# A change to a kernel

A Trainium2 kernel in raw Bass. Each change is traced through the code before it is run; then its result is given, and at the end why.

## The inputs

From the reference program:

~~~python
kernel_name = 'mk_decoder_preln_d1_seqx_r4_0e5453'
~~~

The reference program's inputs, by name, type and shape:

~~~text
x: float32 [8, 512, 256]
ctx_1024: float32 [8, 512, 256]
L0_attn_W_A: float32 [16, 256]
L0_attn_W_V: float32 [256, 256]
L0_attn_W_O: float32 [256, 256]
L0_attn_b_O: float32 [256]
L0_xattn_WK: float32 [256, 256]
L0_xattn_WV: float32 [256, 256]
L0_xattn_WQ: float32 [256, 256]
L0_ffn_router_w: float32 [256, 16]
L0_ffn_wg_r: float32 [16, 256, 64]
L0_ffn_wu_r: float32 [16, 256, 64]
L0_ffn_wd_r: float32 [16, 64, 256]
L0_ffn_wg_s: float32 [2, 256, 128]
L0_ffn_wu_s: float32 [2, 256, 128]
L0_ffn_wd_s: float32 [2, 128, 256]
~~~

## The kernel

This version passes the check below. Parts that the changes do not touch are left out, as marked.

~~~python
from contextlib import ExitStack
import concourse.bass as bass
from concourse import mybir
P = 128
ALU = mybir.AluOpType
ACT = mybir.ActivationFunctionType
AX = mybir.AxisListType
F32 = mybir.dt.float32
F16 = mybir.dt.float16
BF16 = mybir.dt.bfloat16
U32 = mybir.dt.uint32
I32 = mybir.dt.int32
B, S, E = 8, 512, 256
H, D = 16, 16
NE, MR = 16, 64
C = S // P
K2 = E // P
# ... lines 18 to 20 left out
PAD = P
ZROW = PAD + S
# ... lines 23 to 26 left out
X_H = 256.0
X_W = 64.0
X_Z = 4096.0
X_V = 16.0
X_MIX = 64.0
X_QK = 1024.0
X_Q = 256.0
# ... lines 34 to 41 stand in the diff
CONTEXT_AT = {5: (4, (0, 1)), 6: (4, (2, 3)), 7: (5, (0, 1)), 8: (5, (2,))}
CONTEXT_BEFORE = {3: (3, (2,)), 4: (3, (3,))}
SAME_PAIR = {5: 2, 6: 4, 7: 6}
CONTEXT_IN = {2: 6, 3: 7}
# ... lines 46 to 48 left out
    def __init__(self, sem, per_round, before=0):
        self.sem, self.per_round, self.before = sem, per_round, before
    def at(self, n, count):
        return n * self.per_round + (count + self.before)
class Banks:
# ... lines 54 to 58 left out
        self.ready, self.taken = Signal(ready, n, n), Signal(taken, n, n)
    def bank(self, use):
        return self.banks[self.order.index(use) % 2]
    def is_ready(self, it, use):
        return self.ready.at(it, self.order.index(use) + 1)
    def was_ready(self, it, use):
        return self.ready.at(it, self.order.index(use) + 1 - len(self.order))
    def is_taken(self, it, use):
        return self.taken.at(it, self.order.index(use) + 1)
    def is_free(self, it, use):
        return self.taken.at(it, self.order.index(use) - 1)
    def reach(self, eng, signal, it, use=None):
        key = (id(eng), signal is self.ready)
        at = self.reached.get(key, 0)
        to = len(self.order) if use is None else self.order.index(use)
        if to > at:
            eng.wait_ge(signal.sem, signal.at(it, at))
            eng.sem_inc(signal.sem, to - at)
        self.reached[key] = 0 if use is None else to + 1
    def fill(self, pe, it, use):
        self.reach(pe, self.ready, it, use)
        pe.wait_ge(self.taken.sem, self.is_free(it, use))
    def take(self, dve, it, use):
        self.reach(dve, self.taken, it, use)
    def begin(self, eng, signal, use):
        eng.sem_inc(signal.sem, self.order.index(use))
        self.reached[(id(eng), signal is self.ready)] = self.order.index(use)
def three_passes(pe, out, stationary, moving, start, stop, **kw):
    pe.matmul(out, stationary[0], moving[0], start=start, stop=False, **kw)
    pe.matmul(out, stationary[0], moving[1], start=False, stop=False, **kw)
    return pe.matmul(out, stationary[1], moving[0], start=False, stop=stop, **kw)
def decoder_layer(nc, x, xr, ctxT, wa, wv, wo, bo, wq, wk, wvx, rw, gu_s, wd_s, gu_r, wd_r, out):
    with ExitStack() as ctx:
        def sb(name, shape, dt=F32):
            return ctx.enter_context(nc.sbuf_tensor(name, shape, dt))
        def bank(name, shape=(P, 512), dt=F32):
            return ctx.enter_context(nc.psum_tensor(name, list(shape), dt))
        def sem(name):
            return ctx.enter_context(nc.semaphore(name))
        def sig(name, per_batch, before=0):
            return Signal(sem(name), per_batch, before)
# ... lines 100 to 110 left out
        ident = sb("ident", [P, P])
# ... lines 112 to 119 left out
        x_bo = sb("x_bo", [P, C, E])
        h1p = sb("h1p", [P, 2, K2, C, P], F16)
        h1T = sb("h1T", [P, 2, K2, S], F16)
        z_nmax = sb("z_nmax", [H, 1])
        z_bias = sb("z_bias", [H, 1])
        z_exp = sb("z_exp", [H, S])
        z_sum = sb("z_sum", [H, 1])
        z_rsum = sb("z_rsum", [H, 1])
        z_scaled = sb("z_scaled", [H, 1])
        z_parts = sb("z_parts", [H, 2, S], F16)
        toep = sb("toep", [P, 2, H, S], F16)
        val = sb("val", [P, 2, C, E], F16)
        cT_in = sb("cT_in", [P, K2, S])
        cT = sb("cT", [P, 2, K2, S], F16)
        mix = sb("mix", [P, K2, 2, C, P], F16)
        mixT_by_k = sb("mixT", [P, K2, 2, S], F16)
        mixT = mixT_by_k[:].rearrange("p k a s -> p a k s")
        vx = sb("vx", [P, 2, C, E], F16)
        qT = sb("qT", [P, 2, K2, S], F16)
        x_res = sb("x_res", [P, C, E])
        h2 = sb("h2", [P, C, E])
        h2T = sb("h2T", [P, 2, K2, S], F16)
        s_nmax = sb("s_nmax", [P, C])
        s_bias = sb("s_bias", [P, C])
        s_sum = sb("s_sum", [P, C])
# ... lines 145 to 151 stand in the diff
        logit = sb("logit", [P, C, NE])
        top = sb("top", [P, C, 8])
        top_i = sb("top_i", [P, C, 8], U32)
        top_f = sb("top_f", [P, C, 2])
# ... lines 156 to 167 left out
        combT = sb("combT", [NE, S])
        gated = sb("gated", [P, SLOTS, S])
        mid = sb("mid", [P, 2, SLOTS, S], F16)
# ... lines 171 to 176 left out
        loads = [
# ... lines 178 to 185 left out
            ("wd_s", wd_s, w_d[:, :, 0:NSH], NSH, E),
            ("gu_r", gu_r, w_gu[:, :, :, NS:NS + NR], K2, NR),
            ("wd_r", wd_r, w_d[:, :, NSH:MID], PAIRS, E),
# ... lines 189 to 192 left out
        pieces = [(n, slice(None), slice(None)) for n in range(names.index("gu_r"))]
        pieces += [(names.index("gu_r"), slice(k, k + 1), slice(at, at + NR // 2))
                   for k in range(K2) for at in range(0, NR, NR // 2)]
        pieces += [(names.index("wd_r"), slice(at, at + PAIRS // 2), slice(None)) for at in range(0, PAIRS, PAIRS // 2)]
        borrowed = {"gu_s": (x_out, 0), "wd_s": (h3, 0), "wo": (h3, 2), "wvx": (x_res, 0)}
        stage = sb("stage", [P, sum(k * n for name, _, _, k, n in loads if name not in borrowed)])
        staged, at = {}, 0
        for name, _, _, k, n in loads:
            if name in borrowed:
                buffer, c = borrowed[name]
                flat = buffer[:, c:c + k * n // E].rearrange("p c e -> p (c e)")
# ... lines 204 to 206 left out
            staged[name] = flat.rearrange("p (k n) -> p k n", k=k)
        comb_rows = stage[:, 0:PAIRS * S].rearrange("p (q s) -> p q s", q=PAIRS)
        cT_ins = 4 * [cT_in[:], mid[:].rearrange("p a j s -> p (a j s)").bitcast(F32)[:, 0:K2 * S]
                  .rearrange("p (k s) -> p k s", k=K2)]
# ... lines 211 to 217 stand in the diff
                          q_v[1].rearrange("p (a c e) -> p a c e", a=2, c=C)))
        pairs += [pairs[2], pairs[4], pairs[4]]
        pairs[4] = (x_out[:].rearrange("p c e -> p (c e)").bitcast(F16).rearrange("p (a k s) -> p a k s", a=2, k=K2),
                    pairs[4][0].rearrange("p a k s -> p (a k s)").rearrange("p (a c e) -> p a c e", a=2, c=C))
        turned = Banks(TURNED, [bank(f"turned{k}") for k in range(2)], sem("turned_ready"), sem("turned_taken"))
        score = Banks(SCORE, [bank(f"score{k}") for k in range(2)], sem("score_ready"), sem("score_taken"))
        rows = Banks(ROWS, [bank(f"rows{k}") for k in range(2)], sem("rows_ready"), sem("rows_taken"))
        wide = bank("wide", [P, 2, 512])
        comb_dram = nc.dram_tensor("comb_scratch", [NE, S], F32, kind="Internal").ap()
        q_dram = nc.dram_tensor("q_scratch", [B, P, 2 * K2 * S], F16, kind="Internal").ap()
        v_dram = nc.dram_tensor("v_scratch", [B, P, 2 * C * E], F16, kind="Internal").ap()
        z_dram = nc.dram_tensor("z_scratch", [B, 2 * H, ZROW], F16, kind="Internal").ap()
# ... lines 230 to 239 left out
        held = {eng.engine: sem(f"held_{n}") for n, eng in (("dve", nc.vector), ("pool", nc.gpsimd), ("sp", nc.sync))}
        x_loaded = sig("x_loaded", 16)
        xb_loaded = sig("xb_loaded", 16)
        c_loaded = [sem(f"c_loaded{n}") for n in range(B)]
# ... lines 244 to 250 stand in the diff
        aggr_done = [sig(f"aggr_done{n}", 2 if n == 2 else 1) for n in range(3)]
        eps_added = [sig(f"eps_added{n}", 2 if n == 2 else 1) for n in range(3)]
        rstd_done = [sig(f"rstd_done{n}", 2 if n == 2 else 1) for n in range(3)]
# ... lines 254 to 280 left out
        mix_split = sig("mix_split", 2)
        mixT_moved = [sig(f"mixT_moved{g}", 16) for g in range(K2)]
        row_max = sig("row_max", C)
# ... lines 284 to 290 stand in the diff
        top_found = sig("top_found", 1)
        shifted = sig("shifted", 2)
        l_exped = sig("l_exped", 2)
# ... lines 294 to 303 left out
        def hold(eng, signal, value):
            eng.wait_ge(signal.sem, value)
            eng.sem_inc(held[eng.engine], 1)
        def backwards(row):
            return row.rearrange("p (c t) -> p c t", t=P)[:, :, ::-1]
        def parts(t, *index):
            return [t[(slice(None), a, *index)] for a in range(2)]
# ... lines 311 to 322 left out
        def gate_slot(j, late):
            if late and j >= NSH:
                return toep_flat[:, 0:PAIRS * 2 * S].bitcast(F32)[:, (j - NSH) * S:(j - NSH + 1) * S]
            return gated[:, j % SLOTS]
        def mid_slot(j, half, late):
            if late and j >= NSH:
# ... lines 329 to 334 stand in the diff
            return (pairs[n][1][:, half, 2 * (u - K2):2 * (u - K2) + 2].rearrange("p c e -> p (c e)"), X_VX / X_W)
        block = ctx.enter_context(nc.Block())
        @block.sync
        def _(sp):
            def load_x(b, turned_in=None):
                if turned_in is not None:
                    sp.wait_ge(turned.ready.sem, turned.is_ready(turned_in, "h1.1"))
# ... lines 342 to 347 left out
                some = slice(2, C) if first else slice(0, C)
                sp.dma_start(x_in[:, some], rows_of[:, some]).then_inc(x_loaded.sem, 16)
            def load_residual(b):
                if not isinstance(b, int) or b > 0:
                    sp.wait_ge(rows.taken.sem, rows.is_taken(b, "o2"))
                sp.dma_start(x_bo[:], x[b].rearrange("(c p) e -> p c e", p=P)).then_inc(xb_loaded.sem, 16)
            def move_mix(b):
                for g in range(K2):
# ... lines 356 to 361 stand in the diff
                sp.dma_start(h1T[:].rearrange("p a k (c s) -> p (a k c) s", s=P),
                             h1p[:].rearrange("p a k c e -> p (a k c e)"), transpose=True).then_inc(h1T_moved.sem, 16)
            def load_context(n):
                if n >= 2:
                    sp.wait_ge(c_split.sem, c_split.at(n - 2 if n < B - 1 else n - 1, K2))
                sp.dma_start(cT_ins[n], ctxT[n].rearrange("(k p) s -> p k s", p=P)).then_inc(c_loaded[n], 16)
            def store_context(n):
                sp.wait_ge(ctx_taken.sem, ctx_taken.at(n, UNITS))
                for dram, buf, inner in ((q_dram, pairs[n][0], "p a k s -> p (a k s)"),
                                         (v_dram, pairs[n][1], "p a c e -> p (a c e)")):
                    sp.dma_start(dram[n], buf.rearrange(inner)).then_inc(ctx_stored[n], 16)
            def fetch_context(it, b):
                if isinstance(b, int):
                    sp.wait_ge(ctx_stored[b], 32)
                sp.wait_ge(turned.ready.sem, turned.is_ready(it, "p3"))
                sp.dma_start(qT[:].rearrange("p a k s -> p (a k s)"), q_dram[b]).then_inc(ctx_loaded.sem, 16)
                sp.dma_start(vx[:].rearrange("p a c e -> p (a c e)"), v_dram[b]).then_inc(ctx_loaded.sem, 16)
            def spread_comb(it, b):
                sp.wait_ge(turned.taken.sem, turned.is_taken(it, "combT"))
                sp.dma_start(comb_dram, combT[:]).then_inc(comb_stored.sem, 16)
                sp.wait_ge(comb_stored.sem, comb_stored.at(b, 16))
                for at in range(0, PAIRS, PAIRS // 2):
                    for g in range(2):
                        rows_of = bass.AP(comb_dram.tensor, comb_dram.offset + (2 * at + g) * S,
# ... lines 386 to 395 left out
            def load_weights(n):
                name, src, _, _, _ = loads[n]
                sp.dma_start(staged[name], src.rearrange("(k p) n -> p k n", p=P)).then_inc(w_loaded[n], 16)
# ... lines 399 to 402 left out
            for n, name in enumerate(names[:-1]):
# ... lines 404 to 410 left out
                if name == "wo":
# ... lines 412 to 414 left out
                    load_context(1)
            def iteration(it, f, m, d, n, c=None):
                if m and d:
                    move_mix(it - 1)
                if f and m and not d:
                    load_context(4)
                    load_x(it + 1, 0)
                    store_context(1)
                    load_context(5)
                if f:
                    sp.wait_ge(z_split.sem, z_split.at(it, 1))
                    sp.dma_start(z_dram[it, :, PAD:ZROW].rearrange("(a h) s -> h a s", a=2),
# ... lines 427 to 435 left out
                if f:
                    sp.wait_ge(z_stored.sem, z_stored.at(it, 16))
                    if not m:
# ... lines 439 to 451 stand in the diff
                    load_context(2)
                if f and not d:
                    load_residual(it)
                if f and not m:
                    load_context(3)
# ... lines 457 to 470 stand in the diff
                    move_h1(it + 1)
                if d:
                    sp.wait_ge(y_taken.sem, y_taken.at(it - 2, 2))
# ... lines 474 to 480 left out
        def _(pool):
            pool.memset(zeros16[:], 0.0).then_inc(const_made, 1)
            pool.memset(ident[:], 0.0).then_inc(const_made, 1)
# ... lines 484 to 487 left out
            pool.affine_select(out=ident[:], in_=ident[:], compare_op=ALU.not_equal, fill=1.0, base=0,
                               pattern=[[-1, P]], channel_multiplier=1).then_inc(const_made, 1)
            pool.affine_select(out=future[:], in_=future[:], compare_op=ALU.is_ge, fill=NEG, base=0,
# ... lines 491 to 493 left out
            pool.tensor_copy(ident16[:], ident[:]).then_inc(const_made, 1)
            pool.sem_inc(x_kept.sem, 1)
            pool.sem_inc(mid_split.sem, MID)
            def reciprocal_deviation(b, n, half=0):
                some = slice(2 * half, 2 * half + 2) if n == 2 else slice(0, C)
                hold(pool, aggr_done[n], aggr_done[n].at(b, half + 1))
                pool.tensor_scalar(var_eps[n][:, some], mean_var[n][:, some, 1], EPS, X_H ** -2, ALU.add,
                                   ALU.mult).then_inc(eps_added[n].sem, 1)
# ... lines 502 to 504 left out
            def make_shift(b):
                pool.tensor_scalar(minus_mean[:, 2:C], mean_var[1][:, 2:C, 0], -1.0, None,
                                   ALU.mult).then_inc(mean_turned.sem, 1)
                pool.wait_ge(mean_turned.sem, mean_turned.at(b, 1))
                pool.wait_ge(rstd_done[1].sem, rstd_done[1].at(b, 1))
                pool.tensor_tensor(shift[:, 2:C], minus_mean[:, 2:C], rstd[1][:, 2:C], ALU.mult).then_inc(shift_made.sem, 1)
            def part_mid(b, j, late=False):
                pool.wait_ge(mid_hi.sem, mid_hi.at(b, j + 1))
                pool.tensor_tensor(mid_slot(j, 1, late), gate_slot(j, late), mid_slot(j, 0, late),
                                   ALU.subtract).then_inc(mid_split.sem, 1)
# ... lines 515 to 523 left out
            def part_context_columns(n):
                for k in range(K2):
                    pool.wait_ge(c_hi.sem, c_hi.at(n, k + 1))
                    pool.tensor_tensor(cTs[n % 2][:, 1, k], cT_ins[n][:, k], cTs[n % 2][:, 0, k],
                                       ALU.subtract).then_inc(c_split.sem, 1)
# ... lines 529 to 557 left out
            for half in range(2):
# ... lines 559 to 562 left out
                pool.tensor_scalar(var_eps[0][:, some], mean_var[0][:, some, 1], EPS, X_H ** -2, ALU.add,
                                   ALU.mult).then_inc(eps, 1)
# ... lines 565 to 569 left out
        def _(act):
            act.sem_inc(y_stored.sem, 16)
            def part_weights(some):
                for i in some:
# ... lines 574 to 576 left out
                    act.activation(dst[:, 0, k, at], staged[name][:, k, at], ACT.Copy, scale=X_W).then_inc(w_hi, 1)
            def part_product():
                for k in range(K2):
                    act.wait_ge(qk_product, k + 1)
                    act.activation(w_qk[:, 0, k], wide[:, k, 0:E], ACT.Copy,
                                   scale=X_QK / (X_W * X_W * 16)).then_inc(qk_hi, 1)
            def part_turned(it, b, dst, hi, use):
                for k in range(K2):
                    act.wait_ge(turned.ready.sem, turned.is_ready(it, f"{use}.{k}"))
                    act.activation(dst[:, 0, k], turned.bank(f"{use}.{k}")[:], ACT.Copy).then_inc(hi.sem, 1)
            def part_h1(b):
# ... lines 588 to 590 left out
                act.activation(h1p[:, 0].rearrange("p k c e -> p c k e"), x_in[:].rearrange("p c (k e) -> p c k e", k=K2),
                               ACT.Copy).then_inc(h1p_hi.sem, 1)
            def normalise_last(b, it):
                act.wait_ge(shift_made.sem, shift_made.at(b, 1))
                act.wait_ge(turned.ready.sem, turned.was_ready(it, "h2.1"))
                for c in (2, 3):
                    last = act.activation(h2[:, c], x_res[:, c], ACT.Identity, bias=shift[:, c:c + 1],
                                          scale=rstd[1][:, c:c + 1])
                last.then_inc(h2_normed.sem, 1)
            def take_first_mix(g):
                act.wait_ge(mix_ready.sem, mix_ready.at(0, g + 1))
                act.activation(h2[:, :, P * g:P * g + P], wide[:, g].rearrange("p (c e) -> p c e", c=C), ACT.Copy,
                               scale=X_MIX / (X_Z * X_V)).then_inc(mix_taken, 1)
            def take_mix(b, g):
                act.wait_ge(mix_ready.sem, mix_ready.at(b, g + 1))
                act.activation(mix[:, g, 0].rearrange("p c e -> p (c e)"), wide[:, g], ACT.Copy,
                               scale=X_MIX / (X_Z * X_V)).then_inc(mix_hi.sem, 1)
            def part_values(it, b, c):
                act.wait_ge(rows.ready.sem, rows.is_ready(it, f"v{c}"))
                act.activation(val[:, 0, c:c + 2].rearrange("p c e -> p (c e)"), rows.bank(f"v{c}")[:], ACT.Copy,
                               scale=X_V / (X_H * X_W)).then_inc(val_hi.sem, 1)
            def part_context_columns(n):
# ... lines 613 to 615 left out
                for k in range(K2):
                    act.activation(cTs[n % 2][:, 0, k], cT_ins[n][:, k], ACT.Copy).then_inc(c_hi.sem, 1)
            def part_context(n, units):
                if n in SAME_PAIR and 0 in units:
                    act.wait_ge(ctx_stored[SAME_PAIR[n]], 32)
                for u in units:
                    act.wait_ge(ctx_ready.sem, ctx_ready.at(n, u + 1))
                    dst, scale = context_unit(n, u, 0)
                    act.activation(dst, wide[:, u % 2], ACT.Copy, scale=scale).then_inc(ctx_hi.sem, 1)
            def exp_scores(it, b, c):
                act.wait_ge(score_maxed.sem, score_maxed.at(b, c + 1))
# ... lines 627 to 637 stand in the diff
                act.wait_ge(score.ready.sem, score.is_ready(it, f"g{j}"))
                act.activation(gate_slot(j, late), score.bank(f"g{j}")[:], ACT.Tanh,
                               scale=0.5 / (X_H * X_W)).then_inc(tanh_done.sem, 1)
            def part_mid(b, j, late=False):
                act.wait_ge(gated_done.sem, gated_done.at(b, j + 1))
                act.activation(mid_slot(j, 0, late), gate_slot(j, late), ACT.Copy).then_inc(mid_hi.sem, 1)
# ... lines 644 to 647 left out
            def finish(it, b):
# ... lines 649 to 654 left out
                for j in range(AHEAD, MID):
                    tanh(it, b, j, late=True)
                    if j == AHEAD:
# ... lines 658 to 660 left out
            def part_z(b):
                if not isinstance(b, int) or b > 0:
                    act.wait_ge(z_stored.sem, z_stored.at(b, 0))
                act.wait_ge(score.taken.sem, score.is_taken(b, "z"))
                act.activation(z_parts[:, 0], z_exp[:], ACT.Copy, scale=z_rsum[:]).then_inc(z_hi.sem, 1)
            def keep_x(b):
                act.wait_ge(h_ready[2].sem, h_ready[2].at(b, 2))
                act.wait_ge(y_stored.sem, y_stored.at(b, 0))
                act.activation(x_out[:], x_res[:], ACT.Copy).then_inc(x_kept.sem, 1)
            def z_powers(b):
                act.wait_ge(z_maxed.sem, z_maxed.at(b, 2))
                act.activation(z_exp[:], backwards(score.bank("z")[0:H, :]), ACT.Exp, bias=z_bias[:],
                               scale=D ** -0.5 / (X_H * X_W), accum_out=z_sum[:]).then_inc(z_exped.sem, 1)
            def iteration(it, f, m, d, n, c=None):
# ... lines 675 to 708 left out
                if c == 6:
                    act.wait_ge(ctx_stored[4], 32)
# ... lines 711 to 732 left out
                if m:
                    part_turned(it, it - 1, h2T, h2T_hi, "h2")
                if first:
                    part_context(3, (1,))
                if m:
                    exp_scores(it, it - 1, 0)
                    exp_scores(it, it - 1, 1)
# ... lines 740 to 745 stand in the diff
                        part_mid(it - 2, j - 1)
# ... lines 747 to 753 stand in the diff
                            exp_scores(it, it - 1, j - 1)
                    if n and d and j == 6:
                        part_h1(it + 1)
                    if first and j == AHEAD:
# ... lines 758 to 761 left out
                    if first and j == AHEAD + 1:
                        part_context_columns(5)
                if d and m:
                    act.wait_ge(rows.ready.sem, rows.is_ready(it, f"u{MID - 1}"))
                if m:
                    part_turned(it, it - 1, h3T, h3T_hi, "h3")
# ... lines 768 to 773 left out
                elif n:
                    part_turned(it, it + 1, h1T, h1T_hi, "h1")
            part_weights(range(2))
            part_turned(-1, 0, h1T, h1T_hi, "h1")
# ... lines 778 to 786 left out
        def _(dve):
# ... lines 788 to 793 left out
            def part_weights(some):
                for i in some:
# ... lines 796 to 798 left out
                    dve.scalar_tensor_tensor(dst[:, 1, k, at], staged[name][:, k, at], X_W, dst[:, 0, k, at],
                                             ALU.mult, ALU.subtract).then_inc(w_lo, 1)
            def part_product():
                for k in range(K2):
                    dve.wait_ge(qk_hi, k + 1)
                    dve.scalar_tensor_tensor(w_qk[:, 1, k], wide[:, k, 0:E], X_QK / (X_W * X_W * 16), w_qk[:, 0, k],
                                             ALU.mult, ALU.subtract).then_inc(qk_lo, 1)
# ... lines 806 to 824 left out
            def part_turned(it, b, dst, hi, use):
                for k in range(K2):
                    turned.take(dve, it, f"{use}.{k}")
                    dve.wait_ge(hi.sem, hi.at(b, k + 1))
                    dve.tensor_tensor(dst[:, 1, k], turned.bank(f"{use}.{k}")[:], dst[:, 0, k],
                                      ALU.subtract).then_inc(turned.taken.sem, 1)
            def part_h1(b):
                dve.wait_ge(h1p_hi.sem, h1p_hi.at(b - 3, 1))
                hi, lo = (h1p[:, a].rearrange("p k c e -> p c k e") for a in range(2))
                dve.tensor_tensor(lo, x_in[:].rearrange("p c (k e) -> p c k e", k=K2), hi,
                                  ALU.subtract).then_inc(h1p_split.sem, 1)
            def part_mix(b, g):
                dve.wait_ge(mix_hi.sem, mix_hi.at(b - 1, g + 1))
                hi, lo = (mix[:, g, a].rearrange("p c e -> p (c e)") for a in range(2))
                dve.scalar_tensor_tensor(lo, wide[:, g], X_MIX / (X_Z * X_V), hi, ALU.mult,
                                         ALU.subtract).then_inc(mix_split.sem, 1)
            def z_max(b):
                score.take(dve, b, "z")
                dve.wait_ge(score.ready.sem, score.is_ready(b, "z"))
                dve.reduce_max(z_nmax[:], score.bank("z")[0:H, :], AX.X, negate=True).then_inc(z_maxed.sem, 1)
                dve.wait_ge(z_maxed.sem, z_maxed.at(b, 1))
                dve.tensor_scalar(z_bias[:], z_nmax[:], D ** -0.5 / (X_H * X_W), None,
                                  ALU.mult).then_inc(z_maxed.sem, 1)
            def part_values(it, b, c):
                rows.take(dve, it, f"v{c}")
                dve.wait_ge(val_hi.sem, val_hi.at(b, c // 2 + 1))
                dve.scalar_tensor_tensor(val[:, 1, c:c + 2].rearrange("p c e -> p (c e)"), rows.bank(f"v{c}")[:],
                                         X_V / (X_H * X_W), val[:, 0, c:c + 2].rearrange("p c e -> p (c e)"),
                                         ALU.mult, ALU.subtract).then_inc(rows.taken.sem, 1)
            def part_context(n, units):
                for u in units:
                    dve.wait_ge(ctx_hi.sem, ctx_hi.at(n, u + 1))
                    hi, scale = context_unit(n, u, 0)
                    lo, _ = context_unit(n, u, 1)
                    dve.scalar_tensor_tensor(lo, wide[:, u % 2], scale, hi, ALU.mult,
                                             ALU.subtract).then_inc(ctx_taken.sem, 1)
            def score_max(it, b, c):
                score.take(dve, it, f"s{c}")
                dve.wait_ge(score.ready.sem, score.is_ready(it, f"s{c}"))
                dve.reduce_max(s_nmax[:, c:c + 1], score.bank(f"s{c}")[:, 0:P * (c + 1)], AX.X,
                               negate=True).then_inc(row_max.sem, 1)
                dve.wait_ge(row_max.sem, row_max.at(b, c + 1))
                dve.tensor_scalar(s_bias[:, c:c + 1], s_nmax[:, c:c + 1], 1 / (X_Q * X_H), None,
                                  ALU.mult).then_inc(score_maxed.sem, 1)
            def score_sum(it, b, c):
                dve.wait_ge(prob_ready.sem, prob_ready.at(b, c + 1))
                dve.tensor_scalar(s_scaled[:, c:c + 1], s_sum[:, c:c + 1], X_P * X_VX, None,
# ... lines 872 to 883 stand in the diff
                dve.wait_ge(turned.ready.sem, turned.is_ready(it, f"p{c}"))
                dve.scalar_tensor_tensor(x_res[:, c], turned.bank(f"p{c}")[:, 0:E], s_rsum[:, c:c + 1], x_res[:, c],
                                         ALU.mult, ALU.add).then_inc(turned.taken.sem, 1)
            def open_gate(it, b, j, late=False):
                to = gate_slot(j, late)
                score.take(dve, it, f"g{j}")
                rows.take(dve, it, f"u{j}")
                dve.wait_ge(tanh_done.sem, tanh_done.at(b, j + 1))
                dve.scalar_tensor_tensor(to, to, 1.0, score.bank(f"g{j}")[:], ALU.add,
                                         ALU.mult).then_inc(score.taken.sem, 1)
                dve.wait_ge(score.taken.sem, score.is_taken(it, f"g{j}"))
                if j >= NSH and not late:
                    loaded = comb_loaded[2 * (j - NSH) // PAIRS]
                    dve.wait_ge(loaded.sem, loaded.at(b, 32))
                    dve.tensor_tensor(to, to, comb_rows[:, j - NSH], ALU.mult).then_inc(opened.sem, 1)
            def pass_gate(it, b, j, late=False):
# ... lines 900 to 902 left out
                dve.wait_ge(rows.ready.sem, rows.is_ready(it, f"u{j}"))
                dve.scalar_tensor_tensor(to, to, X_MID / (2 * (X_H * X_W) ** 2), rows.bank(f"u{j}")[:], ALU.mult,
                                         ALU.mult).then_inc(rows.taken.sem, 1)
                if j >= NSH and late:
                    return
                dve.wait_ge(rows.taken.sem, rows.is_taken(it, f"u{j}"))
                dve.sem_inc(gated_done.sem, 1)
            def weigh_gate(it, b, j):
                loaded = comb_loaded[2 * (j - NSH) // PAIRS]
                dve.wait_ge(loaded.sem, loaded.at(b, 32))
                dve.wait_ge(rows.taken.sem, rows.is_taken(it, f"u{j}"))
                to = gate_slot(j, True)
                dve.tensor_tensor(to, to, comb_rows[:, j - NSH], ALU.mult).then_inc(gated_done.sem, 1)
# ... lines 916 to 918 left out
            def add_y(b):
                dve.wait_ge(x_kept.sem, x_kept.at(b, 1))
                for g in range(2):
                    dve.wait_ge(y_ready.sem, y_ready.at(b, g + 1))
                    dve.scalar_tensor_tensor(
                        x_out[:, 2 * g:2 * g + 2], wide[:, g].rearrange("p (c e) -> p c e", c=2),
                        1 / (X_MID * X_W), x_out[:, 2 * g:2 * g + 2], ALU.mult, ALU.add).then_inc(y_taken.sem, 1)
# ... lines 926 to 941 left out
            def route(it, b):
                rows.take(dve, it, "logit")
                dve.wait_ge(rows.ready.sem, rows.is_ready(it, "logit"))
                dve.tensor_scalar(logit[:], rows.bank("logit")[:, 0:C * NE].rearrange("p (c e) -> p c e", c=C),
                                  1 / (X_H * X_W), None, ALU.mult).then_inc(rows.taken.sem, 1)
# ... lines 947 to 954 left out
                dve.tensor_tensor(e2_in[:], top[:, :, 1], top[:, :, 0], ALU.subtract).then_inc(shifted.sem, 1)
                dve.tensor_tensor(l_shift[:], logit[:], top[:, :, 0:1].to_broadcast([P, C, NE]),
                                  ALU.subtract).then_inc(shifted.sem, 1)
                dve.wait_ge(top_found.sem, top_found.at(b, 1))
                dve.tensor_copy(top_f[:], top_i[:, :, 0:2]).then_inc(weighed.sem, 1)
            def z_invert(b):
                dve.wait_ge(z_exped.sem, z_exped.at(b, 1))
                dve.tensor_scalar(z_scaled[:], z_sum[:], 1 / X_Z, None, ALU.mult).then_inc(z_summed.sem, 1)
                dve.wait_ge(z_summed.sem, z_summed.at(b, 1))
                dve.reciprocal(z_rsum[:], z_scaled[:]).then_inc(score.taken.sem, 1)
            def part_z(b):
                dve.wait_ge(z_hi.sem, z_hi.at(b, 1))
                dve.scalar_tensor_tensor(z_parts[:, 1], z_exp[:], z_rsum[:], z_parts[:, 0], ALU.mult,
                                         ALU.subtract).then_inc(z_split.sem, 1)
            def weigh(b):
# ... lines 970 to 973 left out
                dve.scalar_tensor_tensor(w_den[:], l_sum[:], 1e-9, w_one[:], ALU.mult, ALU.add).then_inc(weighed.sem, 1)
# ... lines 975 to 977 left out
                dve.tensor_tensor(w_2[:], w_1[:], e2[:], ALU.mult).then_inc(weighed.sem, 1)
# ... lines 979 to 988 left out
            def take_comb(it):
                turned.take(dve, it, "combT")
                dve.wait_ge(turned.ready.sem, turned.is_ready(it, "combT"))
                dve.tensor_copy(combT[:], turned.bank("combT")[0:NE, :]).then_inc(turned.taken.sem, 1)
# ... lines 993 to 998 left out
            def iteration(it, f, m, d, n, c=None):
# ... lines 1000 to 1053 left out
                if m:
                    dve.wait_ge(x_biased.sem, x_biased.at(it - 1, 1))
                    dve.wait_ge(x_kept.sem, x_kept.at(it - 2, 1))
                    for k in range(0, C, 2):
                        rows.take(dve, it, f"o{k}")
                        dve.wait_ge(rows.ready.sem, rows.is_ready(it, f"o{k}"))
# ... lines 1060 to 1074 left out
                if m:
                    normalise(it - 1, it, 1, x_res, h2)
# ... lines 1077 to 1083 left out
                if m:
                    part_turned(it, it - 1, h2T, h2T_hi, "h2")
# ... lines 1086 to 1092 left out
                        score_max(it, it - 1, k)
                    for k in range(2):
                        score_sum(it, it - 1, k)
                for j in range(AHEAD, MID):
# ... lines 1097 to 1102 stand in the diff
                        attended(it, C - 1)
                        for c in (C - 2, C - 1):
                            hold(dve, turned.taken, turned.is_taken(it, f"p{c}"))
# ... lines 1106 to 1113 stand in the diff
                        pass_gate(it, it - 2, j)
                    if m:
                        if 0 <= at - 1 < C - 1:
                            attended(it, at - 1)
                        if 0 <= at - 2 < C - 2:
                            hold(dve, turned.taken, turned.is_taken(it, f"p{at - 2}"))
# ... lines 1120 to 1180 left out
        def _(pe):
# ... lines 1182 to 1215 left out
            def project_mix(it, first):
                for use in ("o0", "o2"):
                    rows.fill(pe, it, use)
                    for k in range(K2):
                        if use == "o0" and first:
                            pe.wait_ge(turned.taken.sem, turned.is_taken(it, f"mix.{k}"))
# ... lines 1222 to 1229 left out
            def context(n, units):
                if 0 in units:
                    pe.wait_ge(c_split.sem, c_split.at(n, K2))
                for u in units:
                    if ctx_taken.at(n, u - 1) > 0:
                        pe.wait_ge(ctx_taken.sem, ctx_taken.at(n, u - 1))
                    for c in range(2):
                        for k in range(K2):
# ... lines 1238 to 1243 left out
                            else:
                                at = P * (2 * (u - K2) + c)
                                last = three_passes(pe, wide[:, u % 2, E * c:E * c + E],
                                                    parts(cTs[n % 2], k, slice(at, at + P)),
                                                    parts(w_vx, k, slice(None)), start=(k == 0), stop=(k == K2 - 1))
                    last.then_inc(ctx_ready.sem, 1)
            def logits(it):
                rows.fill(pe, it, "logit")
                pe.wait_ge(turned.taken.sem, turned.is_taken(it - 1, "h3.1"))
                for q in range(C):
                    for k in range(K2):
                        last = three_passes(pe, rows.bank("logit")[:, NE * q:NE * q + NE],
                                            parts(h3T, k, slice(P * q, P * q + P)), parts(w_r, k, slice(None)),
                                            start=(k == 0), stop=(k == K2 - 1))
                last.then_inc(rows.ready.sem, 1)
            def z_product(b):
                score.fill(pe, b, "z")
                for k in range(K2):
                    last = three_passes(pe, score.bank("z")[0:H, :], parts(w_a, k, slice(None)),
                                        parts(h1T, k, slice(None)), start=(k == 0), stop=(k == K2 - 1))
                last.then_inc(score.ready.sem, 1)
            def toeplitz(it, b, g):
                first = isinstance(b, int) and b == 0
# ... lines 1267 to 1273 stand in the diff
                for n in range(H // 2):
                    head = H // 2 * g + n
                    acc = wide[:, g].rearrange("p (c h d) -> p c h d", c=C, d=D)[:, :, n]
                    for delta in range(C):
                        last = three_passes(pe, acc[:, delta:C, :], parts(toep, head, slice(P * delta, P * delta + P)),
                                            parts(val, slice(0, C - delta), slice(D * head, D * head + D)),
                                            start=(delta == 0), stop=(delta == C - 1), skip_group_check=True)
                last.then_inc(mix_ready.sem, 1)
            def scores(it, c):
                n = P * (c + 1)
                to = score.bank(f"s{c}")
                score.fill(pe, it, f"s{c}")
                for k in range(K2):
                    three_passes(pe, to[:, 0:n], parts(qT, k, slice(P * c, P * c + P)), parts(h2T, k, slice(0, n)),
# ... lines 1288 to 1305 stand in the diff
                halves = ((0, score, f"g{j}"), (P, rows, f"u{j}"))
                for at, banks, use in halves[::-1] if j == AHEAD and not late else halves[some]:
                    banks.fill(pe, it, use)
                    for k in range(K2):
                        last = three_passes(pe, banks.bank(use)[:],
                                            parts(w_gu, k, slice(2 * P * j + at, 2 * P * j + at + P)),
                                            parts(h3T, k, slice(None)), start=(k == 0), stop=(k == K2 - 1))
                    last.then_inc(banks.ready.sem, 1)
            def turn_comb(it):
                turned.fill(pe, it, "combT")
                pe.wait_ge(weighed.sem, weighed.at(it - 2, 8))
                for c in range(C):
                    last = pe.transpose(turned.bank("combT")[0:NE, P * c:P * c + P], comb[:, c], ident[:])
                last.then_inc(turned.ready.sem, 1)
            def down(b, j, late=False):
                pe.wait_ge(mid_split.sem, mid_split.at(b, j + 1))
                halves = [mid_slot(j, a, late) for a in range(2)]
                for c in range(C):
                    last = three_passes(pe, wide[:, c // 2, E * (c % 2):E * (c % 2) + E],
                                        [half[:, P * c:P * c + P] for half in halves], parts(w_d, j, slice(None)),
# ... lines 1326 to 1347 left out
            def iteration(it, f, m, d, n, c=None):
# ... lines 1349 to 1351 left out
                if f and m and (not d or c == 6):
                    pe.wait_ge(turned.taken.sem, turned.is_taken(it - 1, "h1.1"))
# ... lines 1354 to 1400 left out
                if m:
                    turn_halves(it, "h2", h2, h_ready[1], it - 1, h2_normed)
                if d:
                    gate_up(it, 2, some=slice(1, 2))
# ... lines 1405 to 1408 left out
                if m:
# ... lines 1410 to 1412 left out
                    pe.wait_ge(turned.taken.sem, turned.is_taken(it, "h2.1"))
# ... lines 1414 to 1417 left out
                for j in range(AHEAD, MID):
                    if d and m and j == MID - 1:
                        gate_up(it, j, some=slice(0, 1))
                        turn_halves(it, "h3", h3, h_ready[2], it - 1)
                        gate_up(it, j, some=slice(1, 2))
                    elif d:
# ... lines 1424 to 1439 stand in the diff
                        down(it - 2, j - 1)
                    if d and (C + 1 if m else AHEAD) < j < MID - 1:
                        down(it - 2, j - 2)
                if m and not d:
                    turn_halves(it, "h3", h3, h_ready[2], it - 1)
# ... lines 1445 to 1452 left out
                elif n:
                    pe.wait_ge(h_ready[0].sem, h_ready[0].at(it + 1, 2))
                    turn(it, "h1", x_in)
# ... lines 1456 to 1476 left out
            pe.wait_ge(turned.taken.sem, turned.is_taken(-1, "h1.1"))
# ... lines 1478 to 1528 left out
~~~

## The check

Each version is built for the chip and then run in the instruction-level simulator with its race detector on. The run must end, and the outputs must be finite and agree with the reference within bounds. A version can fail by a data race, a semaphore race, a deadlock, NaN or inf, wrong values, a read of memory that it has not written, or a refusal by the build. The simulator fills memory that was never written with NaN and refuses most reads of bytes that still belong to an earlier tile.

## Change 1, to the kernel above

~~~diff
--- before.py
+++ after.py
@@ -34,8 +34,7 @@
 X_VX = 16.0
 X_P = 4096.0
 X_MID = 16.0
-TURNED = ["mix.0", "mix.1", "combT", "h2.0", "h2.1", "pt0", "pt1", "p0", "pt2", "p1", "pt3", "p2", "p3", "h3.0", "h3.1",
-          "h1.0", "h1.1", "none"]
+TURNED = ["mix.0", "mix.1", "combT", "h2.0", "h2.1", "p0", "p1", "p2", "p3", "h3.0", "h3.1", "h1.0", "h1.1", "none"]
 SCORE = ["z", "g0", "g1", "g2", "s0", "s1", "g3", "s2", "g4", "s3", "g5", "g6", "g7", "g8", "g9", "none"]
 ROWS = ["logit", "v0", "v2", "u0", "o0", "o2", "u1", "u2", "u3", "u4", "u5", "u6", "u7", "u8", "u9", "none"]
 AHEAD = 3
@@ -145,7 +144,7 @@
         s_scaled = sb("s_scaled", [P, C])
         s_rsum = sb("s_rsum", [P, C])
         prob = sb("prob", [P, 2, S])
-        probT = sb("probT", [P, 2, 2, S], F16)
+        probT = sb("probT", [P, P * C * (C + 1)], F16)
         h3 = sb("h3", [P, C, E])
         x_out = sb("x_out", [P, C, E])
         h3T = sb("h3T", [P, 2, K2, S], F16)
@@ -211,7 +210,7 @@
         cT_ins[7] = cT_in[:]
         toep_flat = toep[:].rearrange("p a h s -> p (a h s)")
         cTs = [cT[:], w_q_k[:].rearrange("p w a k e -> p (w a k e)").rearrange("p (a k s) -> p a k s", a=2, k=K2)]
-        pairs = [(qT[:], vx[:]), (h3T[:], probT[:].rearrange("p a n (k e) -> p a (n k) e", e=E))]
+        pairs = [(qT[:], vx[:]), (h3T[:], probT[:, 0:2 * C * E].rearrange("p (a c e) -> p a c e", a=2, e=E))]
         for n in range(3):
             q_v = [stage[:, 1024 * (2 * n + i):1024 * (2 * n + i + 1)].bitcast(F16) for i in range(2)]
             pairs.append((q_v[0].rearrange("p (a k s) -> p a k s", a=2, k=K2),
@@ -244,7 +243,7 @@
         ctx_stored = [sem(f"ctx_stored{n}") for n in range(B)]
         ctx_loaded = sig("ctx_loaded", 32)
         z_stored = sig("z_stored", 16)
-        toep_loaded = sig("toep_loaded", 32)
+        toep_loaded = sig("toep_loaded", 48, -16)
         first_toep_loaded = sem("first_toep_loaded")
         y_stored = sig("y_stored", 16, 16)
         stats_done = [sig(f"stats_done{n}", 2 if n == 2 else 1) for n in range(3)]
@@ -284,7 +283,9 @@
         score_maxed = sig("score_maxed", C)
         prob_ready = sig("prob_ready", C)
         prob_scaled = sig("prob_scaled", C)
-        probT_hi = sig("probT_hi", C)
+        prob_hi = sig("prob_hi", C)
+        prob_split = sig("prob_split", C)
+        prob_moved = [sig(f"prob_moved{c}", 16) for c in range(C)]
         x_kept = sig("x_kept", 1, 1)
         logit_copied = sig("logit_copied", 1)
         topped = sig("topped", 1)
@@ -329,6 +330,13 @@
                 at = PAIRS * 2 * S + ((j - NSH) * 2 + half) * S
                 return toep_flat[:, at:at + S]
             return mid[:, half, j % SLOTS]
+        def prob_parts(c):
+            at = 2 * P * (7, 0, 4, 0)[c]
+            return h2[:].rearrange("p c e -> p (c e)").bitcast(F16)[:, at:at + 2 * P * (c + 1)]
+        def probT_parts(c):
+            return probT[:, P * c * (c + 1):P * (c + 1) * (c + 2)]
+        def half_of(t, a):
+            return t.rearrange("p (a s) -> p a s", a=2)[:, a]
         def context_unit(n, u, half):
             if u < K2:
                 return pairs[n][0][:, half, u], X_Q / X_QK
@@ -356,6 +364,13 @@
                     hold(sp, mix_split, mix_split.at(b - 1, g + 1))
                     sp.dma_start(mixT_by_k[:, g].rearrange("p a (c s) -> p (a c) s", s=P),
                                  mix[:, g].rearrange("p a c e -> p (a c e)"), transpose=True).then_inc(mixT_moved[g].sem, 16)
+            def move_prob(b, c):
+                hold(sp, prob_split, prob_split.at(b, c + 1))
+                sp.dma_start(probT_parts(c).rearrange("p (n s) -> p n s", s=P), prob_parts(c), transpose=True).then_inc(prob_moved[c].sem, 16)
+            def load_toeplitz(it, a, heads, signal):
+                src = z_dram[it, a * H:(a + 1) * H, PAD - P + 1:ZROW][heads]
+                skewed = bass.AP(src.tensor, src.offset, [[1, P], [ZROW, heads.stop - heads.start], [1, S]])
+                sp.dma_start(toep[:, a, heads], skewed).then_inc(signal, 16)
             def move_h1(b):
                 sp.wait_ge(rows.ready.sem, rows.is_ready(b - 1, "v2"))
                 hold(sp, h1p_split, h1p_split.at(b - 3, 1))
@@ -439,13 +454,12 @@
                         sp.wait_ge(pads_stored, 16)
                     if m:
                         sp.wait_ge(mix_ready.sem, mix_ready.at(it - 1, 2))
-                    for g in range(1 if m else 2):
-                        heads = slice(0, H) if m else slice(H // 2 * g, H // 2 * g + H // 2)
-                        for a in range(2):
-                            src = z_dram[it, a * H:(a + 1) * H, PAD - P + 1:ZROW][heads]
-                            skewed = bass.AP(src.tensor, src.offset, [[1, P], [ZROW, heads.stop - heads.start], [1, S]])
-                            sp.dma_start(toep[:, a, heads], skewed).then_inc(
-                                toep_loaded.sem if m or g else first_toep_loaded, 16)
+                        load_toeplitz(it, 0, slice(0, H), toep_loaded.sem)
+                    else:
+                        for g in range(2):
+                            for a in range(2):
+                                load_toeplitz(it, a, slice(H // 2 * g, H // 2 * g + H // 2),
+                                              toep_loaded.sem if g else first_toep_loaded)
                 if f and not m:
                     sp.wait_ge(first_toep_loaded, 32)
                     load_gates(1)
@@ -457,14 +471,29 @@
                     load_weights(len(loads) - 1)
                 if f and m and not d:
                     store_context(2)
-                    store_context(3)
-                    load_context(6)
-                    store_context(4)
-                    store_context(5)
                 if c is not None:
                     store_context(c)
                     if c + 1 < B:
                         load_context(c + 1)
+                if m:
+                    if f and not d:
+                        sp.wait_ge(ctx_stored[1], 32)
+                    move_prob(it - 1, 0)
+                    move_prob(it - 1, 1)
+                if f and m:
+                    load_toeplitz(it, 1, slice(0, H // 2), toep_loaded.sem)
+                if f and m and not d:
+                    store_context(3)
+                    load_context(6)
+                if m:
+                    move_prob(it - 1, 2)
+                if f and m:
+                    load_toeplitz(it, 1, slice(H // 2, H), toep_loaded.sem)
+                if m:
+                    move_prob(it - 1, 3)
+                if f and m and not d:
+                    store_context(4)
+                    store_context(5)
                 if f and m:
                     fetch_context(it, it)
                 if n and d:
@@ -627,11 +656,12 @@
                 n = P * (c + 1)
                 act.activation(prob[:, c % 2, 0:n], score.bank(f"s{c}")[:, 0:n], ACT.Exp, bias=s_bias[:, c:c + 1],
                                scale=1 / (X_Q * X_H), accum_out=s_sum[:, c:c + 1]).then_inc(prob_ready.sem, 1)
-            def part_prob(it, b, c):
-                act.wait_ge(turned.ready.sem, turned.is_ready(it, f"pt{c}"))
-                n = P * (c + 1)
-                act.activation(probT[:, 0, c % 2, 0:n], turned.bank(f"pt{c}")[:, 0:n], ACT.Copy,
-                               scale=X_P).then_inc(probT_hi.sem, 1)
+            def part_prob(b, c):
+                act.wait_ge(prob_ready.sem, prob_ready.at(b, c + 1))
+                if c == C - 1:
+                    act.wait_ge(prob_moved[1].sem, prob_moved[1].at(b, 16))
+                act.activation(half_of(prob_parts(c), 0), prob[:, c % 2, 0:P * (c + 1)], ACT.Copy,
+                               scale=X_P).then_inc(prob_hi.sem, 1)
             def tanh(it, b, j, late=False):
                 if not late or j < NSH:
                     act.wait_ge(mid_split.sem, mid_split.at(b, j + 1 - SLOTS))
@@ -740,6 +770,9 @@
                 for j in range(AHEAD, MID):
                     if d and j < MID - 1:
                         part_mid(it - 2, j - 1)
+                    if m and j == AHEAD:
+                        part_prob(it - 1, 0)
+                        part_prob(it - 1, 1)
                     if d:
                         tanh(it, it - 2, j)
                     if d and j == MID - 1:
@@ -747,7 +780,8 @@
                     if first and j == AHEAD:
                         act.wait_ge(ctx_stored[1], 32)
                     if m and j < C + AHEAD:
-                        part_prob(it, it - 1, j - AHEAD)
+                        if AHEAD < j < C + 2:
+                            part_prob(it - 1, j - 2)
                         if first and j in CONTEXT_BEFORE:
                             part_context(*CONTEXT_BEFORE[j])
                         if j - 1 < C:
@@ -872,12 +906,11 @@
                                   ALU.mult).then_inc(prob_scaled.sem, 1)
                 dve.wait_ge(prob_scaled.sem, prob_scaled.at(b, c + 1))
                 dve.reciprocal(s_rsum[:, c:c + 1], s_scaled[:, c:c + 1]).then_inc(score.taken.sem, 1)
-            def part_prob(it, b, c):
-                turned.take(dve, it, f"pt{c}")
-                dve.wait_ge(probT_hi.sem, probT_hi.at(b, c + 1))
-                n = P * (c + 1)
-                dve.scalar_tensor_tensor(probT[:, 1, c % 2, 0:n], turned.bank(f"pt{c}")[:, 0:n], X_P,
-                                         probT[:, 0, c % 2, 0:n], ALU.mult, ALU.subtract).then_inc(turned.taken.sem, 1)
+            def part_prob(b, c):
+                dve.wait_ge(prob_hi.sem, prob_hi.at(b, c + 1))
+                hi, lo = (half_of(prob_parts(c), a) for a in range(2))
+                dve.scalar_tensor_tensor(lo, prob[:, c % 2, 0:P * (c + 1)], X_P, hi, ALU.mult,
+                                         ALU.subtract).then_inc(prob_split.sem, 1)
             def attended(it, c):
                 turned.take(dve, it, f"p{c}")
                 dve.wait_ge(score.taken.sem, score.is_taken(it, f"s{c}"))
@@ -1097,6 +1130,9 @@
                     at = j - AHEAD
                     if m and at == C + 1:
                         normalise(it - 1, it, 2, x_res, h3, 1)
+                    if m and not at:
+                        part_prob(it - 1, 0)
+                        part_prob(it - 1, 1)
                     if d:
                         open_gate(it, it - 2, j)
                     if m and at == C:
@@ -1106,8 +1142,8 @@
                             last = statistics(2, x_res, [c])
                         aggregate(it - 1, 2, last, 1)
                         normalise(it - 1, it, 2, x_res, h3)
-                    if m and at < C:
-                        part_prob(it, it - 1, at)
+                    if m and 1 <= at < C - 1:
+                        part_prob(it - 1, at + 1)
                     if first and j in CONTEXT_BEFORE:
                         part_context(*CONTEXT_BEFORE[j])
                     if d:
@@ -1267,7 +1303,7 @@
                 if first and g == 0:
                     pe.wait_ge(first_toep_loaded, 32)
                 elif first or g == 0:
-                    pe.wait_ge(toep_loaded.sem, toep_loaded.at(b, 32))
+                    pe.wait_ge(toep_loaded.sem, toep_loaded.at(b, 48))
                 if g == 0:
                     pe.wait_ge(rows.taken.sem, rows.is_taken(it - 1, "v2"))
                 pe.wait_ge(y_taken.sem, y_taken.at(b, g - 3))
@@ -1288,18 +1324,12 @@
                                  start=(k == 0), stop=False, skip_group_check=True)
                 pe.matmul(to[:, n - P:n], ident16[:], future[:], start=False, stop=True,
                           skip_group_check=True).then_inc(score.ready.sem, 1)
-            def turn_probs(it, b, c):
-                turned.fill(pe, it, f"pt{c}")
-                pe.wait_ge(prob_ready.sem, prob_ready.at(b, c + 1))
+            def attend(it, b, c):
+                turned.fill(pe, it, f"p{c}")
+                pe.wait_ge(prob_moved[c].sem, prob_moved[c].at(b, 16))
                 for t in range(c + 1):
-                    last = pe.transpose(turned.bank(f"pt{c}")[:, P * t:P * t + P], prob[:, c % 2, P * t:P * t + P],
-                                        ident[:])
-                last.then_inc(turned.ready.sem, 1)
-            def attend(it, c):
-                turned.fill(pe, it, f"p{c}")
-                pe.wait_ge(turned.taken.sem, turned.is_taken(it, f"pt{c}"))
-                for t in range(c + 1):
-                    last = three_passes(pe, turned.bank(f"p{c}")[:, 0:E], parts(probT, c % 2, slice(P * t, P * t + P)),
+                    last = three_passes(pe, turned.bank(f"p{c}")[:, 0:E],
+                                        [half_of(probT_parts(c), a)[:, P * t:P * t + P] for a in range(2)],
                                         parts(vx, t, slice(None)), start=(t == 0), stop=(t == c))
                 last.then_inc(turned.ready.sem, 1)
             def gate_up(it, j, late=False, some=slice(None)):
@@ -1424,16 +1454,14 @@
                         gate_up(it, j)
                     if m:
                         at = j - AHEAD
-                        if at < C:
-                            turn_probs(it, it - 1, at)
                         if first and j in CONTEXT_BEFORE:
                             context(*CONTEXT_BEFORE[j])
                         if d and 0 <= at - 1 < C:
-                            attend(it, at - 1)
+                            attend(it, it - 1, at - 1)
                         if j - 1 < C:
                             scores(it, j - 1)
                         if not d and 0 <= at - 1 < C:
-                            attend(it, at - 1)
+                            attend(it, it - 1, at - 1)
                     if first and j in CONTEXT_AT:
                         context(*CONTEXT_AT[j])
                     if d and m and j <= C:
~~~

### Trace

1. Hunks in order.
- TURNED loses pt0..pt3 and has 14 entries.
- probT goes from [P,2,2,512] to flat [P,2560] F16.
- pairs[1] uses its first 2048 columns.
- toep_loaded becomes 48 per round, offset -16.
- probT_hi goes; prob_hi, prob_split and four prob_moved arrive.
- prob_parts lays F16 views on h2; probT_parts and half_of are added.
- SP gains move_prob and load_toeplitz. The toeplitz half a=1 is loaded later, between prob moves, and the stores of contexts 3 to 5 and load 6 are resequenced.
- ACT and DVE part_prob read prob in SBUF and write h2's bytes. Their calls move.
- PE waits 48, loses turn_probs, and attend waits prob_moved.

2. TURNED indices: mix.0 0, mix.1 1, combT 2, h2.0 3, h2.1 4, p0 5, p1 6, p2 7, p3 8, h3.0 9, h3.1 10, h1.0 11, h1.1 12, none 13. The length is even, so banks keep their parity across rounds. PE fills p0..p3 at j=4..7 and h3 at j=9 or after the loop. DVE takes p0, p1, p2 at j=4, 5, 6 and p3 at j=7 through `attended(it, C - 1)`. Filling p2 needs taken count 6, which is p0's. The orders agree.

3. Shapes. probT_parts(c) is [128c(c+1), 128(c+1)(c+2)): 0..256, 256..768, 768..1536, 1536..2560, exactly the new width. prob_parts: c=0 1792..2048, c=1 0..512, c=2 1024..1792, c=3 0..1024, within h2's 2048 F16. Widths match at 256(c+1). Block n = a(c+1)+t is transposed as in move_h1, giving key on partitions and query on the free axis. That is what `half_of(probT_parts(c), a)[:, P * t:P * t + P]` needs as stationary against vx block t. Values carry X_P as before, and the denominator is still `X_P * X_VX`.

4. Is the DMA transpose legal? F16, 128 partitions, SBUF to SBUF, on SP: the Trainium skill's DMA page asks for 2-byte data, partitions in multiples of 16, an SBUF destination and 32-byte alignment. Slice offsets are multiples of 512 bytes. For the bases, h1T and mixT are both transpose destinations in the passing kernel, separated by five [H,1] fp32 tensors; either tensors are padded to the alignment or the check does not bite. All transposes shown are on SP, one stream, so the corruption between two streams does not arise.

5. Does ACT overwrite h2 while PE still transposes it? ACT's `part_turned(it, it - 1, h2T, h2T_hi, "h2")` waits for h2.1 ready before the loop, after PE's reads. part_prob(0) follows on the same engine. At it=1 the first mix in h2 is consumed earlier still, before normalise refills h2.

6. Overlap of c=3 with c=1. ACT waits `prob_moved[1].at(b, 16)` before writing hi of c=3, and DVE writes lo only after prob_hi. The other ranges are disjoint. In the next iteration h2 is rewritten by DVE after it passed `attended(it, C - 1)`, hence after p3 ready, and PE reached p3 only after waiting on all four moves. ACT's normalise_last comes through shift_made and after ACT's own h3 wait, behind p3 on PE.

7. The prob slots: exp_scores(2) rewrites prob[:,0]. ACT reads that slot, and DVE now reads the same slot too. exp_scores(2) waits score_maxed for c=2. The score order has g3 before s2, so DVE cannot take s2 before open_gate(3), and at j=3 both part_prob calls stand before open_gate. For slot 1, s3 comes after g4, thus after j=3 too. In the next round exp(0) waits a score_max that follows part_prob(3). At it=1 there is no gate call, so the printed SCORE order alone does not place score_max(2); its loop call is left out. The prologue's visible loop pairs with `for k in range(2)` sums, and PE produces s2 only at j=3. An early position of score_max(2), before part_prob in DVE's stream, is not evident in the printed lines.

8. probT reuse. Next iteration's move waits prob_split, incremented by DVE after the previous attended(3), so PE's reads are done. At it=1 probT holds context 1: `sp.wait_ge(ctx_stored[1], 32)` precedes move_prob(0,0). Columns 2048..2560 belong to no pair. attend's vx is still ordered behind DVE through prob_split and the move.

9. toep_loaded counts: it=0 adds 32, and at(0,48)=32. it=1 adds 16+16+16, and at(1,48)=80. Each wait needs every increment so far, and the next a=0 load follows `mix_ready.at(it - 1, 2)`, after PE's wait. Both late halves are behind that same wait on SP, so reads of the old toep are finished.

10. Deadlock at it=1. SP: store 2, moves 0 and 1, toep, store 3, load 6, move 2, toep, move 3, stores 4 and 5.
- Moves 0 and 1 need DVE at j=3, fed by ACT part_prob before its other j=3 work, which needs only exp 0 and 1.
- Store 3 needs context(3,(3,)) at j=4: PE issues it before scores(3) and attend(p0); ACT and DVE handle it after part_prob(2), which needs no move 2.
- Load 6 needs c_split of context 4. ACT's call for 4 is left out; columns(5) is printed at j=4, and nothing printed makes 4 wait for move 2.
- ACT part_prob(3) at j=5 needs only move 1. PE attend(p2) at j=6 needs move 2, and PE's context(4,(0,1)) sits at j=5 before it.

No cycle appears.

11. Deadlock in the steady loop. ACT j=3: part_prob 0 and 1, tanh(3), exp(2). DVE: part_prob 0 and 1, then open_gate(3). PE j=4: gate_up(4), attend(p0), scores(3). p0 needs move 0 alone. DVE j=5: open_gate(5), part_prob(3), pass_gate(5); ACT j=5: tanh(5), then part_prob(3), the same order. PE attend(p3) at j=7 needs the split from j=5. Store c=6 and load 7 now precede the moves on SP; the units of context 6 are in omitted lines, though ACT's `if c == 6` guard stands before h2's split, which suggests they run early.

12. Delayed stores. ctx_stored[4] is still waited on by ACT at c == 6, and ctx_stored[2] by part_context(5), whose store was not moved. Store 5 reads stage, which comb_rows later overwrites. It was already asynchronous there; the wait that orders the two is not traced here.

13. Operands and space. ACT writes F16 in SBUF from fp32; DVE reads two SBUF inputs both starting at partition 0, so the quadrant hang does not apply. probT grows by 1024 bytes per partition, and semaphores by five net; neither total can be formed from the page.

14. Weighing: no printed line shows a fault. The riskiest access is the F16 overlay on h2, closed by the h2.1 wait at its start, by `prob_moved[1].at(b, 16)` for c=3, and by PE's move waits at the end. What remains is the omitted placement of score_max(2), the context 6 units and the untraced comb_rows guard. The forecast is a pass.

Verdict before the run: it passes the check (chance of passing: 80 in 100).

### Result

The version passed the check. It also gave the right result on a Trainium2 chip.

## Why change 1 passed

A near version failed with a data race:

~~~text
RaceCondition: Single-core race (core 0)
WRITE(h2) without proper synchronization with prior op READ(h2) that updates prob_moved0 to 16, but this WRITE only waited on prob_moved0 >= 0. The prior op is SDMA packets on HWDGE queue of SP (qSPDynamicHW) engines 0,1,2,3,4,5,6,7,8,9,10,11,12,13,14,15 (#37 on engine 0).
Prior Instruction I-109 :  SP DmaTransposeAnt out=[dt.float16@probT_set:[[2560, 128], [128, 2], [1, 128]]] in=[dt.float16@h2_set:[[2048, 128], [1, 256]]] tile_src_rows=16 tile_src_cols=128  update:S[prob_moved0]+=16
[cut]
~~~

From that version to this one:

~~~diff
--- before.py
+++ after.py
@@ -332,5 +332,5 @@
             return mid[:, half, j % SLOTS]
         def prob_parts(c):
-            at = 2 * P * (C - 1) * (c % 2)
+            at = 2 * P * (7, 0, 4, 0)[c]
             return h2[:].rearrange("p c e -> p (c e)").bitcast(F16)[:, at:at + 2 * P * (c + 1)]
         def probT_parts(c):
@@ -659,4 +659,6 @@
             def part_prob(b, c):
                 act.wait_ge(prob_ready.sem, prob_ready.at(b, c + 1))
+                if c == C - 1:
+                    act.wait_ge(prob_moved[1].sem, prob_moved[1].at(b, 16))
                 act.activation(half_of(prob_parts(c), 0), prob[:, c % 2, 0:P * (c + 1)], ACT.Copy,
                                scale=X_P).then_inc(prob_hi.sem, 1)
~~~

The layout of the four probability blocks on h2 is where it could break. Each block is written by ACT and DVE and read by a DMA that SP starts, so an earlier DMA's read of the same bytes is ordered only by a wait, here the one on its semaphore.

In the near version `at = 2 * P * (C - 1) * (c % 2)` puts blocks 0 to 3 at F16 columns 0..256, 768..1280, 0..768 and 768..1792. Block 2 covers block 0, block 3 covers block 1, and `part_prob` waits on no move. The message reports a write to h2 against the DMA read that raises prob_moved0, a read of 256 columns, with the writer having waited only for `prob_moved0 >= 0`. The writer is cut; likely it is ACT's first half of block 2, columns 0..384.

Here `(7, 0, 4, 0)[c]` gives 1792..2048, 0..512, 1024..1792 and 0..1024. Only blocks 1 and 3 overlap. Block 3's first half is 0..512, all of block 1; its second half is 512..1024. So one ACT wait suffices: `act.wait_ge(prob_moved[1].sem, prob_moved[1].at(b, 16))`.

The rule comes from the message, and from the DMA page: only the full 16 means that a DMA is done.

The trace in hindsight. The forecast was right. Steps 3 and 6 decided it: the ranges, the one overlap and its wait. Recounted: p2's fill needs 6 taken, the toeplitz waits are 32 and 80, probT grows by 1024 bytes and the semaphores by five net.

Step 7 left score_max(2) open because its call is left out, step 11 left context 6 and step 12 the comb_rows guard open, and step 4 guessed at base alignment. The pass shows no race or deadlock from these in the simulated run, and the right result on a chip shows that the transposes work there. The hidden lines themselves remain unseen.

To carry over. When DMA source blocks are overlaid on one reused buffer, list each block's column range, and for every overlapping pair find the wait that proves the earlier DMA done (here the one for its full 16) before the later block's first write.
